# A change to a kernel

A Trainium2 kernel in Tile for eight cores. Each change is traced through the code before it is run; then its result is given, and at the end why.

## The inputs

From the reference program:

~~~python
kernel_name = 'mk_recurrent_d1_jaxref_r4_bee71b'
~~~

The reference program's inputs, by name, type and shape, before any split over the cores:

~~~text
L0_attn_x: bfloat16 [8, 512, 512]
L0_attn_W_in: bfloat16 [2048, 512]
L0_attn_conv_w: bfloat16 [1024, 1, 4]
L0_attn_conv_b: bfloat16 [1024]
L0_attn_W_x: bfloat16 [33, 1024]
L0_attn_A_log: bfloat16 [1024, 16]
L0_attn_dt_bias: bfloat16 [1024]
L0_attn_out_W: bfloat16 [512, 1024]
L0_attn_D: bfloat16 [1024]
L0_ffn_ln1_w: bfloat16 [512]
L0_ffn_ln2_w: bfloat16 [512]
L0_ffn_Wq: bfloat16 [512, 512]
L0_ffn_Wk: bfloat16 [512, 512]
L0_ffn_Wv: bfloat16 [512, 512]
L0_ffn_Wo: bfloat16 [512, 512]
L0_ffn_A: bfloat16 [512, 16]
L0_ffn_B: bfloat16 [16, 2048]
L0_ffn_W_in_base: bfloat16 [2048, 512]
L0_ffn_W_up_base: bfloat16 [2048, 512]
L0_ffn_W_down: bfloat16 [512, 2048]
~~~

## The kernel

This version passes the check below.

~~~python
import contextlib
import concourse.bass as bass
import concourse.tile as tile
from concourse import mybir
F32 = mybir.dt.float32
BF = mybir.dt.bfloat16
OP = mybir.AluOpType
ACT = mybir.ActivationFunctionType
AX = mybir.AxisListType
GROUP = [list(range(8))]
def input_shard_spec():
    return {"L0_attn_x": (("core_a", "core_b", "hbm"), None, None)}
def kernel(tc, ins, outs):
    nc = tc.nc
    out = outs[0]
    x_in = ins["L0_attn_x"]
    PE, DVE, SC, GP, SP = nc.tensor, nc.vector, nc.scalar, nc.gpsimd, nc.sync
    TC = 64
    NCH = 512 // TC
    NSTEP = NCH * 4
    with contextlib.ExitStack() as es:
        cp = es.enter_context(tc.sbuf_pool(name="cp", bufs=1))
        wp = es.enter_context(tc.sbuf_pool(name="wp", bufs=2))
        pmm = es.enter_context(tc.psum_pool(name="pmm", bufs=3))
        parg = es.enter_context(tc.psum_pool(name="parg", bufs=1))
        pyp = es.enter_context(tc.psum_pool(name="pyp", bufs=1))
        es.enter_context(tc.manual_schedule())
        pend = []
        live = [0]
        def pop1():
            n, fn, _ = pend.pop(0)
            fn()
            live[0] -= n
        def mm_tile(shape, dt=F32):
            while live[0] >= 3:
                pop1()
            live[0] += 1
            return pmm.tile(shape, dt, name="mm", tag="mm")
        def after(fn, key=None, n=1):
            pend.append((n, fn, key))
        def need(*keys):
            while any(k in keys for _, _, k in pend):
                pop1()
        def flush():
            while pend:
                pop1()
        late = []
        def half_start():
            todo = late[:]
            late.clear()
            for fn in todo:
                fn()
            flush()
        def t1k(dt=BF, shape=(128, 512)):
            return wp.tile(list(shape), dt, name="t1k", tag="t1k", bufs=4)
        def t1p():
            return wp.tile([128, 512], BF, name="t1p", tag="t1p", bufs=5)
        x_sb = cp.tile([128, 4, 512], BF, name="x_sb")
        xv = x_in[0].rearrange("(tt p) d -> p tt d", p=128)
        SP.dma_start(out=x_sb[:, 0, :], in_=xv[:, 0, :])
        cw = cp.tile([128, 8, 4], BF, name="cw")
        SC.dma_start(out=cw[:], in_=ins["L0_attn_conv_w"][:, 0, :].rearrange("(j p) k -> p j k", p=128))
        winx = cp.tile([128, 4, 1024], BF, name="winx", tag="W0")
        winz = cp.tile([128, 4, 1024], BF, name="winz", tag="W1")
        W_in = ins["L0_attn_W_in"]
        for q in range(2):
            SP.dma_start_transpose(winx[:, :, q * 512:(q + 1) * 512], W_in[q * 512:(q + 1) * 512, :])
        wx_n = cp.tile([33, 1024], BF, name="wx_n", tag="qk")
        SC.dma_start(out=wx_n[:], in_=ins["L0_attn_W_x"][:, :])
        al = wp.tile([128, 8, 16], BF, name="al", bufs=1)
        SC.dma_start(out=al[:], in_=ins["L0_attn_A_log"][:, :].rearrange("(j g) s -> g j s", g=128))
        cbm = cp.tile([128, 1024], BF, name="cbm", tag="w2")
        DVE.memset(cbm[:], 0.0)
        SC.dma_start(out=cbm[0:1, :], in_=ins["L0_attn_conv_b"][:].unsqueeze(0))
        dtb = wp.tile([128, 8], BF, name="dtb", bufs=1)
        SC.dma_start(out=dtb[:], in_=ins["L0_attn_dt_bias"][:].rearrange("(p j) -> p j", p=128))
        dcol = cp.tile([128, 8], BF, name="dcol")
        SP.dma_start(out=x_sb[:, 1:4, :], in_=xv[:, 1:4, :])
        SP.dma_start(out=dcol[:], in_=ins["L0_attn_D"][:].rearrange("(j p) -> p j", p=128))
        ln1 = cp.tile([128, 4], BF, name="ln1")
        ln2 = cp.tile([128, 4], BF, name="ln2")
        SP.dma_start(out=ln1[:], in_=ins["L0_ffn_ln1_w"][:].rearrange("(k p) -> p k", p=128))
        SP.dma_start(out=ln2[:], in_=ins["L0_ffn_ln2_w"][:].rearrange("(k p) -> p k", p=128))
        setup = cp.tile([128, 3, 128], F32, name="setup")
        identf = setup[:, 0, :]
        ident = cp.tile([128, 128], BF, name="ident")
        GP.memset(identf, 1.0)
        GP.affine_select(out=identf, in_=identf, compare_op=OP.is_equal, fill=0.0, base=0,
                         pattern=[[-1, 128]], channel_multiplier=1)
        GP.tensor_copy(ident[:], identf)
        caus = cp.tile([128, 128], BF, name="caus")
        GP.memset(caus[:], 1.0)
        GP.affine_select(out=caus[:], in_=caus[:], compare_op=OP.is_ge, fill=0.0, base=0,
                         pattern=[[1, 128]], channel_multiplier=-1)
        SC.preload_act_table_set("exp_and_others")
        ones = cp.tile([128, 128], BF, name="ones")
        DVE.memset(ones[:], 0.5)
        onesm = setup[:, 1, :]
        DVE.memset(onesm, 1.0 / 1024.0)
        xs = cp.tile([128, 8, 515], BF, name="xs", tag="B1")
        DVE.memset(xs[:, :, 0:3], 0.0)
        abuf = []
        for i in range(2):
            a = cp.tile([128, 32, TC], F32, name=f"abuf{i}")
            DVE.memset(a[:, :, 0:1], 0.0)
            abuf.append(a)
        mlo = cp.tile([128, 1], F32, name="mlo")
        DVE.tensor_reduce(mlo[:], setup[:, 0, 1::32], AX.X, OP.add)
        maskj = cp.tile([128, 8], F32, name="maskj")
        maskh = cp.tile([128, 8], BF, name="maskh")
        DVE.tensor_reduce(maskj[:], identf.rearrange("p (s j) -> p j s", j=8), AX.X, OP.add)
        DVE.tensor_scalar(maskh[:], maskj[:], 0.5, None, OP.mult)
        cmz = [cp.tile([128, 66 * 32], BF, name=f"cmz{i}") for i in range(2)]
        mv = cp.tile([128, 4, 2], F32, name="mv")
        rs = cp.tile([128, 2, 4], F32, name="rs")
        mhalf = cp.tile([128, 2, 4], F32, name="mhalf")
        DVE.memset(mhalf[:], -0.5)
        xnT = cp.tile([128, 4, 512], BF, name="xnT", tag="xnT")
        h1T = cp.tile([128, 4, 512], BF, name="h1T", tag="h1T")
        h2T = cp.tile([128, 4, 512], BF, name="h2T")
        def ln_stats(lo, hi):
            for tt in range(lo, hi):
                st = wp.tile([128, 6], F32, name="st")
                DVE.bn_stats(st[:], x_sb[:, tt, :])
                DVE.bn_aggr(mv[:, tt, :], st[:])
            DVE.tensor_scalar(rs[:, 0, lo:hi], mv[:, lo:hi, 1], 1e-5, None, OP.add)
            DVE.tensor_scalar(rs[:, 1, lo:hi], mv[:, lo:hi, 1], 1.0 + 1e-6, 1e-11, OP.mult, OP.add)
            GP.tensor_tensor(rs[:, :, lo:hi], rs[:, :, lo:hi], mhalf[:, :, lo:hi], OP.pow)
        def xn_tile(tt, w):
            xn = t1k()
            DVE.tensor_scalar(xn[:], x_sb[:, tt, :], mv[:, tt, 0:1], rs[:, w, tt:tt + 1], OP.subtract, OP.mult)
            return xn
        def xnT_tile(tt, xn):
            pt = mm_tile([128, 4, 128], BF)
            for k in range(4):
                PE.transpose(pt[:, k, :], xn[:, k * 128:(k + 1) * 128], ident[:])
            after(lambda: DVE.tensor_copy(xnT[:, :, tt * 128:(tt + 1) * 128], pt[:]), "xnT")
        cdiag = cp.tile([128, 8, 4, 128], BF, name="cdiag", tag="B2")
        cwf = cp.tile([128, 8, 4], F32, name="cwf")
        def cdiag_dve(j):
            for k in range(4):
                DVE.tensor_scalar(cdiag[:, j, k, :], ident[:], cwf[:, j, k:k + 1], None, OP.mult)
        ln_stats(0, 1)
        DVE.tensor_scalar(cwf[:], cw[:], 0.5, None, OP.mult)
        DVE.memset(cmz[0][:], 0.0)
        xn0 = xn_tile(0, 0)
        cdiag_dve(0)
        xnT_tile(0, xn0)
        flush()
        cdiag_dve(1)
        cdiag_dve(2)
        ef = setup[:, 2, :].rearrange("p (s j) -> p s j", j=8)
        SC.activation(ef.rearrange("p s j -> p j s"), al[:], ACT.Exp)
        for j in range(4, 8):
            for k in range(4):
                SC.activation(cdiag[:, j, k, :], ident[:], ACT.Copy, scale=cwf[:, j, k:k + 1])
        SC.preload_act_table_set("silu_and_others")
        efm = setup[:, 2, :]
        e3 = wp.tile([128, 3, 128], BF, name="e3", bufs=1)
        for k in range(2):
            GP.tensor_copy(e3[:, k, :], efm)
        GP.tensor_tensor(e3[:, 2, :], efm, e3[:, 0, :], OP.subtract)
        atr = cp.tile([128, 4, 8, 128], BF, name="atr")
        ad = nc.dram_tensor("a_rows", [3, 128, 128], BF)
        SP.dma_start(out=ad[:, :, :].rearrange("k g m -> g k m"), in_=e3[:])
        for r in range(4):
            SP.dma_start(out=atr[32 * r:32 * r + 3, :, :, :].rearrange("k c q m -> k c (q m)"),
                         in_=ad[:, :, :].rearrange("k (c r q) m -> r k c (q m)", c=4, r=4)[r])
        ddiag = cp.tile([128, 8, 128], BF, name="ddiag")
        dcf = cp.tile([128, 8], F32, name="dcf")
        GP.tensor_copy(dcf[:], dcol[:])
        for j in range(8):
            GP.tensor_scalar(ddiag[:, j, :], ident[:], dcf[:, j:j + 1], 0.5, OP.mult, OP.mult)
        wxT = cp.tile([128, 8, 33], BF, name="wxT")
        wrep = cp.tile([128, 2, 8, 128], BF, name="wrep", tag="na")
        for jh in range(2):
            p = mm_tile([128, 4, 128])
            for j4 in range(4):
                j = jh * 4 + j4
                for k in range(4):
                    PE.matmul(p[:, j4, :], winx[:, k, j * 128:(j + 1) * 128], xnT[:, k, 0:128],
                              start=(k == 0), stop=(k == 3))
            live[0] -= 1
            DVE.tensor_copy(xs[:, jh * 4:jh * 4 + 4, 3:131], p[:])
            if jh == 0:
                cdiag_dve(3)
                pw = mm_tile([128, 8, 34], BF)
                for k in range(8):
                    PE.transpose(pw[:, k, 0:33], wx_n[:, k * 128:(k + 1) * 128], ident[0:33, 0:33])
                DVE.tensor_copy(wxT[:], pw[:, :, 0:33])
                live[0] -= 1
        dts = wp.tile([128, 1], F32, name="dts", bufs=1)
        DVE.tensor_reduce(dts[:], dtb[:], AX.X, OP.add)
        for w in range(2):
            SC.copy(wrep[:, w, :, :].rearrange("p k (s j) -> p k s j", j=8),
                    wxT[:, :, 16 * w:16 * w + 16].unsqueeze(3).to_broadcast([128, 8, 16, 8]))
        dtm = cp.tile([128, 1], F32, name="dtm")
        acol = cp.tile([128, 128], F32, name="acol")
        def dt_consts():
            pm = mm_tile([128, 129])
            PE.matmul(pm[:, 0:1], onesm, dts[:], start=True, stop=True)
            PE.transpose(pm[:, 1:129], efm, identf)
            DVE.tensor_copy(dtm[:], pm[:, 0:1])
            DVE.tensor_scalar(acol[:], pm[:, 1:129], -1.0, None, OP.mult)
            live[0] -= 1
        ln_stats(1, 4)
        xns = [xn_tile(tt, 0) for tt in range(1, 4)]
        scratch = [nc.dram_tensor(f"xsc{c}", [8, 128, TC], BF) for c in range(NCH)]
        sz = cp.tile([128, 8, 512], BF, name="sz")
        st_ = [dict() for _ in range(4)]
        def inproj():
            need("xnT")
            for j in range(8):
                p = mm_tile([128, 384])
                for k in range(4):
                    PE.matmul(p[:], winx[:, k, j * 128:(j + 1) * 128], xnT[:, k, 128:512],
                              start=(k == 0), stop=(k == 3))
                after(lambda j=j, p=p: SC.copy(xs[:, j, 131:515], p[:]), f"xs{j // 4}")
                yield 0.8
        def zproj(lo, hi):
            need("xnT")
            for j in range(lo, hi):
                p = mm_tile([128, 512])
                for k in range(4):
                    PE.matmul(p[:], winz[:, k, j * 128:(j + 1) * 128], xnT[:, k, :],
                              start=(k == 0), stop=(k == 3))
                def c(j=j, p=p):
                    th = t1k()
                    SC.activation(th[:], p[:], ACT.Tanh, scale=0.5)
                    DVE.scalar_tensor_tensor(sz[:, j, :], th[:], 1.0, p[:], OP.add, OP.mult)
                after(c, "sz")
                yield 1.0
        def conv(P):
            xc = cp.tile([128, 8, 128], BF, name=f"xc{P}")
            st_[P]["xc"] = xc
            for jh in range(2):
                need(f"xs{jh}")
                p = mm_tile([128, 4, 128])
                for j4 in range(4):
                    j = jh * 4 + j4
                    for k in range(4):
                        PE.matmul(p[:, j4, :], cdiag[:, j, k, :], xs[:, j, P * 128 + k:P * 128 + k + 128],
                                  start=(k == 0), stop=False)
                    PE.matmul(p[:, j4, :], cbm[:, j * 128:(j + 1) * 128], ones[:], start=False, stop=True)
                def c(jh=jh, p=p):
                    pf = p[:].rearrange("p j t -> p (j t)")
                    xo = xc[:, jh * 4:jh * 4 + 4, :].rearrange("p j t -> p (j t)")
                    if P == 0:
                        SC.activation(xo, pf, ACT.Silu, scale=2.0)
                    else:
                        th = t1k()
                        SC.activation(th[:], pf, ACT.Tanh)
                        DVE.scalar_tensor_tensor(xo, th[:], 1.0, pf, OP.add, OP.mult)
                    if jh == 1:
                        for cc in range(1 if P == 0 else 2):
                            SP.dma_start(out=scratch[P * 2 + cc][:, :, :].rearrange("j g t -> g j t"),
                                         in_=xc[:, :, cc * TC:(cc + 1) * TC])
                after(c, f"xc{P}")
                yield 2.0
        def pqs(Ps):
            for P in Ps:
                need(f"xc{P}")
                xc = st_[P]["xc"]
                pq = mm_tile([128, 3, 128])
                for w in range(3):
                    for k in range(8):
                        lw = wxT[:, k, 32:33].to_broadcast([128, 128]) if w == 0 else wrep[:, w - 1, k, :]
                        PE.matmul(pq[:, w, :], lw, xc[:, k, :], start=(k == 0), stop=(k == 7))
                def c2(P=P, pq=pq, vm=None):
                    dt = wp.tile([128, 128], F32, name="dt")
                    DVE.scalar_tensor_tensor(dt[:], pq[:, 0, :], dtm[:], vm[:], OP.add, OP.max)
                    dh = wp.tile([128, 128], BF, name="dh")
                    DVE.tensor_copy(dh[:], dt[:])
                    rr = cp.tile([128, 128], BF, name=f"rr{P}")
                    DVE.scalar_tensor_tensor(rr[:], dh[:], mlo[:], dt[:], OP.mult, OP.subtract)
                    bdt = cp.tile([128, 128], BF, name=f"bdt{P}")
                    DVE.tensor_tensor(bdt[:], pq[:, 1, :], dt[:], OP.mult)
                    cb = cp.tile([128, 128], BF, name=f"cb{P}")
                    SC.copy(cb[:], pq[:, 2, :])
                    a0 = cp.tile([128, 2, 128], BF, name=f"a0{P}")
                    for cc in range(2):
                        SC.activation(a0[:, cc, :], acol[:], ACT.Exp, scale=dt[:, cc * TC:cc * TC + 1])
                    st_[P].update(rr=rr, bdt=bdt, cb=cb, a0=a0)
                    st_[P][f"done{P}"] = True
                    live[0] -= 1
                def c(P=P, pq=pq, c2=c2):
                    vm = wp.tile([128, 128], F32, name="vm")
                    DVE.tensor_scalar(vm[:], pq[:, 0, :], dtm[:], 30.0, OP.add, OP.min)
                    SC.activation(vm[:], vm[:], ACT.Exp)
                    SC.activation(vm[:], vm[:], ACT.Ln, bias=1.0)
                    late.append(lambda: c2(vm=vm))
                after(c, f"pq{P}", 0)
                yield 1.6
        us, pas, hs = {}, {}, {}
        HALF = "half"
        def uload(n):
            if n >= NSTEP:
                return
            c, pc = divmod(n, 4)
            if f"done{c // 2}" not in st_[c // 2]:
                run_until(c // 2)
            u = wp.tile([128, 32, TC], BF, name="u", bufs=4)
            SP.dma_start(out=u[:].rearrange("p g t -> p (g t)"),
                         in_=scratch[c][:, pc * 32:(pc + 1) * 32, :].rearrange("j g t -> j (g t)")
                         .unsqueeze(0).to_broadcast([16, 8, 32 * TC]))
            us[n] = u
        def umul(n, e, bs=(0, 1)):
            if n >= NSTEP:
                return
            c, pc = divmod(n, 4)
            P, cc = divmod(c, 2)
            u = us[n]
            gs = slice(pc * 32, (pc + 1) * 32)
            for b in bs:
                ub = u[:, b * 16:b * 16 + 16, :]
                e.tensor_tensor(ub, ub, st_[P]["bdt"][:, cc * TC:(cc + 1) * TC].unsqueeze(1)
                                .to_broadcast([128, 16, TC]), OP.mult)
            if c > 0 and 1 in bs:
                tmp = wp.tile([128, 32], F32, name="tmp")
                GP.tensor_tensor(tmp[:], st_[P]["a0"][:, cc, gs], hs[c - 1][:, gs, TC - 1], OP.mult)
                GP.tensor_tensor(u[:, :, 0], u[:, :, 0], tmp[:], OP.add)
        def args(n):
            if n >= NSTEP:
                return
            c, pc = divmod(n, 4)
            P, cc = divmod(c, 2)
            pas[n] = [parg.tile([128, 8, TC], F32, name=f"arg{r}") for r in range(4)]
            for q in range(8):
                for r in range(4):
                    PE.matmul(pas[n][r][:, q, :], atr[32 * r:32 * r + 3, pc, q, :],
                              st_[P]["rr"][32 * r:32 * r + 3, cc * TC:(cc + 1) * TC], start=True, stop=True)
        def exps(n, b):
            if n >= NSTEP:
                return
            a = abuf[n % 2]
            for r in (2 * b, 2 * b + 1):
                SC.activation(a[:, r * 8:r * 8 + 8, 1:TC], pas[n][r][:, :, 1:TC], ACT.Exp)
        def scan(n, b):
            c, pc = divmod(n, 4)
            if c not in hs:
                hs[c] = wp.tile([128, 128, TC], BF, name="h")
            lo = pc * 32 + b * 16
            DVE.tensor_tensor_scan(hs[c][:, lo:lo + 16, :].rearrange("p g t -> p (g t)"),
                                   abuf[n % 2][:, b * 16:b * 16 + 16, :].rearrange("p g t -> p (g t)"),
                                   us[n][:, b * 16:b * 16 + 16, :].rearrange("p g t -> p (g t)"),
                                   0.0, OP.mult, OP.add)
        def cmz_write(c):
            P, cc = divmod(c, 2)
            DVE.tensor_tensor(cmz[c % 2][:, 32:32 + 64 * 32].rearrange("p (t x) -> p t x", x=32)[:, :, 0:8],
                              st_[P]["cb"][:, cc * TC:(cc + 1) * TC].unsqueeze(2).to_broadcast([128, TC, 8]),
                              maskh[:].unsqueeze(1).to_broadcast([128, TC, 8]), OP.mult)
        def ycalc(c):
            P, cc = divmod(c, 2)
            S = st_[P]
            cz = cmz[c % 2]
            tsl = slice(cc * TC, (cc + 1) * TC)
            py = pyp.tile([128, 4, 128], F32, name="py")
            yT = wp.tile([128, 4, 128], BF, name="yT")
            h = hs[c]
            for s in range(4):
                for t4 in range(4):
                    for i in range(4):
                        t = s * 16 + i * 4 + t4
                        o = 32 + 32 * t - 8 * t4
                        PE.matmul(py[32 * i:32 * i + 32, s, :], cz[:, o:o + 32], h[:, :, t],
                                  start=(t4 == 0), stop=(t4 == 3), skip_group_check=True)
            after(lambda: SC.copy(yT[:], py[:]), f"yT{c}", 0)
            yield 1.8
            yield HALF
            need(f"yT{c}")
            p2 = mm_tile([128, TC, 8])
            for s in range(4):
                PE.matmul(p2[:, s * 16:s * 16 + 16, :].rearrange("p t j -> p (t j)"), yT[:, s, :], ident[:],
                          start=True, stop=False, skip_group_check=True)
            for j in range(8):
                PE.matmul(p2[:, :, j], ddiag[:, j, :], S["xc"][:, j, tsl], start=False, stop=True,
                          skip_group_check=True)
            szc = sz[:, :, c * TC:(c + 1) * TC]
            after(lambda: DVE.tensor_tensor(szc, p2[:].rearrange("p t j -> p j t"), szc, OP.mult), f"yg{c}")
            yield 0.7
        g2 = cp.tile([128, 4, 512], BF, name="g2", tag="xnT")
        W = {}
        def outproj(P):
            need(f"yg{2 * P}", f"yg{2 * P + 1}", f"g2{P}")
            p = mm_tile([128, 512])
            for j in range(8):
                PE.matmul(p[:], sz[:, j, P * 128:(P + 1) * 128], W["owT"][:, j, :], start=(j == 0), stop=(j == 7))
            fin = t1k()
            fo = t1k()
            DVE.scalar_tensor_tensor(fin[:], p[:], 0.5, g2[:, P, :], OP.mult, OP.mult)
            live[0] -= 1
            DVE.tensor_tensor(fo[:], fin[:], x_sb[:, P, :], OP.add)
            ev = cp.tile([128, 8, 512], BF, name="ev", tag=("W0", "W1", "B1", "B2")[P])
            with tc.collective(replica_groups=GROUP, shared_outs=[ev[:]], sems=1) as cc:
                (recv,) = cc.sems
                cc.remote_dma_broadcast_einops(ev[:], fo[:], remote_sem=recv, repeat="R p f -> S p R f")
                cc.wait_inc(recv, 16, acquire=[ev[:]])
            SP.dma_start(out=out[:, P * 128:(P + 1) * 128, :].rearrange("r p f -> p r f"), in_=ev[:])
        def load_z():
            for q in range(2):
                SP.dma_start_transpose(winz[:, :, q * 512:(q + 1) * 512], W_in[1024 + q * 512:1536 + q * 512, :])
        def load_qk(w):
            if w == 0:
                W["wqkT"] = cp.tile([128, 2, 4, 512], BF, name="wqkT", tag="C1")
            SP.dma_start_transpose(W["wqkT"][:, w, :, :], ins[("L0_ffn_Wq", "L0_ffn_Wk")[w]][:, :])
        def load_vo():
            W["wvo"] = cp.tile([128, 2, 4, 512], BF, name="wvo", tag="C2")
            SP.dma_start(out=W["wvo"][:, 0, :, :], in_=ins["L0_ffn_Wv"][:, :].rearrange("(k p) d -> p k d", p=128))
            SP.dma_start(out=W["wvo"][:, 1, :, :], in_=ins["L0_ffn_Wo"][:, :].rearrange("(k p) d -> p k d", p=128))
            W["am"] = cp.tile([128, 4, 16], BF, name="am")
            SP.dma_start(out=W["am"][:], in_=ins["L0_ffn_A"][:, :].rearrange("(k p) r -> p k r", p=128))
        def htrans():
            xh = xn_tile(0, 1)
            for tt in range(4):
                nxt = xn_tile(tt + 1, 1) if tt < 3 else None
                if tt % 2 == 0:
                    yield HALF
                pt = mm_tile([128, 4, 128], BF)
                for k in range(4):
                    PE.transpose(pt[:, k, :], xh[:, k * 128:(k + 1) * 128], ident[:])
                xh = nxt
                def c(tt=tt, pt=pt):
                    sl = slice(tt * 128, (tt + 1) * 128)
                    DVE.tensor_tensor(h1T[:, :, sl], pt[:], ln1[:].unsqueeze(2).to_broadcast([128, 4, 128]), OP.mult)
                    DVE.tensor_tensor(h2T[:, :, sl], pt[:], ln2[:].unsqueeze(2).to_broadcast([128, 4, 128]), OP.mult)
                after(c, "hT")
                yield 1.2
        w2 = cp.tile([128, 4, 256], BF, name="w2", tag="w2x")
        vw = cp.tile([128, 4, 16, 17], BF, name="vw")
        woa = wp.tile([128, 4, 4, 16], BF, name="woa", bufs=1)
        qk = [None]
        def qkproj(w):
            need("hT")
            if qk[0] is None:
                qk[0] = cp.tile([128, 2, 4, 512], BF, name="qk", tag="qk")
            for m in range(4):
                p = mm_tile([128, 512])
                for k in range(4):
                    PE.matmul(p[:], W["wqkT"][:, w, k, m * 128:(m + 1) * 128], h1T[:, k, :],
                              start=(k == 0), stop=(k == 3))
                after(lambda m=m, p=p: SC.copy(qk[0][:, w, m, :], p[:]), "qk")
                yield 1.0
        def woa_stage():
            wvo, am = W["wvo"], W["am"]
            pw = mm_tile([128, 4, 16])
            for e in range(4):
                for o in range(4):
                    PE.matmul(pw[:, e, :], wvo[:, 1, o, e * 128:(e + 1) * 128], am[:, o, :],
                              start=(o == 0), stop=(o == 3))
            GP.memset(woa[:], 0.0)
            GP.memset(vw[:, :, :, 16:17], 1.0)
            def c():
                for i in range(4):
                    SC.copy(woa[32 * i:32 * i + 32, :, i, :], pw[32 * i:32 * i + 32, :, :])
            after(c, "woa")
            yield 0.7
        def w2_stage():
            need("woa")
            for d in range(4):
                p = mm_tile([128, 4, 64])
                for e in range(4):
                    PE.matmul(p[:, e, :], W["wvo"][:, 0, e, d * 128:(d + 1) * 128],
                              woa[:, e, :, :].rearrange("p h r -> p (h r)"), start=True, stop=True)
                after(lambda d=d, p=p: SC.copy(w2[:, d, :], p[:].rearrange("p e m -> p (e m)")), "w2")
                yield 0.3
        def vw_stage():
            need("w2", "hT")
            for tt in range(4):
                p = mm_tile([128, 256])
                for k in range(4):
                    PE.matmul(p[:], h1T[:, k, tt * 128:(tt + 1) * 128], w2[:, k, :], start=(k == 0), stop=(k == 3))
                after(lambda tt=tt, p=p: SC.copy(vw[:, tt, :, 0:16], p[:].rearrange("p (h r) -> p h r", r=16)), "vw")
                yield 0.6
        scale = 1.0 / (32.0 ** 0.5)
        na_ = [None]
        def scores(i, mp, pts):
            need("qk")
            rows = slice(32 * i, 32 * i + 32)
            for kt in range(4):
                n = 512 - 128 * kt
                per = 2 if n <= 256 else 1
                for m0 in range(0, 2, per):
                    p = mm_tile([128, per, n])
                    for q in range(per):
                        m = mp * 2 + m0 + q
                        PE.matmul(p[:, q, :], qk[0][rows, 1, m, kt * 128:(kt + 1) * 128],
                                  qk[0][rows, 0, m, kt * 128:512], start=True, stop=True)
                    after(lambda p=p, m0=m0, per=per, kt=kt, n=n: SC.activation(
                        pts[:, m0:m0 + per, kt, 0:n], p[:], ACT.Exp, scale=scale), ("pt", i, mp))
                    yield 0.55
            after(lambda: DVE.tensor_tensor(
                pts[:, :, :, 0:128], pts[:, :, :, 0:128],
                caus[:].unsqueeze(1).unsqueeze(1).to_broadcast([128, 2, 4, 128]), OP.mult), ("pt", i, mp), 0)
        def pv(i, mp, pts):
            need(("pt", i, mp), "vw")
            if na_[0] is None:
                na_[0] = cp.tile([128, 4, 16, 17], F32, name="na", tag="na")
            na = na_[0]
            p = mm_tile([128, 4, 2, 17])
            for qt in range(4):
                for m in range(2):
                    for kt in range(qt + 1):
                        o = (qt - kt) * 128
                        PE.matmul(p[:, qt, m, :], pts[:, m, kt, o:o + 128], vw[:, kt, (mp * 2 + m) * 4 + i, :],
                                  start=(kt == 0), stop=(kt == qt))
            def c():
                for m in range(2):
                    DVE.tensor_copy(na[:, :, (mp * 2 + m) * 4 + i, :], p[:, :, m, :])
            after(c, "na")
            yield 1.2
        def attn_scores():
            prev = None
            for g in range(8):
                i, mp = divmod(g, 2)
                pts = cp.tile([128, 2, 4, 512], BF, name="pts", tag="C2" if g % 2 else "C1")
                yield from scores(i, mp, pts)
                if prev is not None:
                    yield from pv(*prev)
                prev = (i, mp, pts)
            yield from pv(*prev)
        rec = cp.tile([128, 4, 16], F32, name="rec")
        at = cp.tile([128, 4, 16], F32, name="at")
        md = cp.tile([128, 4, 16], BF, name="md")
        hac = cp.tile([128, 4, 16], F32, name="hac")
        mdT = cp.tile([128, 512], BF, name="mdT")
        def attn_end1():
            need("na", "hT")
            na = na_[0]
            am = W["am"]
            ha = mm_tile([128, 4, 16])
            for tt in range(4):
                for k in range(4):
                    PE.matmul(ha[:, tt, :], h2T[:, k, tt * 128:(tt + 1) * 128], am[:, k, :],
                              start=(k == 0), stop=(k == 3))
            after(lambda: SC.copy(hac[:], ha[:]), "hac")
            DVE.reciprocal(rec[:], na[:, :, :, 16])
            yield HALF
            tmps = []
            for tt in range(4):
                tmp = t1k(F32, (128, 16, 16))
                GP.tensor_tensor(tmp[:], na[:, tt, :, 0:16], rec[:, tt, :].unsqueeze(2).to_broadcast([128, 16, 16]), OP.mult)
                tmps.append(tmp)
            GP.memset(mdT[:], 0.0)
            yield HALF
            for tt in range(4):
                DVE.tensor_reduce(at[:, tt, :], tmps[tt][:].rearrange("p h r -> p r h"), AX.X, OP.add)
            SC.activation(at[:], at[:], ACT.Tanh)
            yield HALF
            need("hac")
            DVE.scalar_tensor_tensor(md[:], at[:], 0.1, hac[:], OP.mult, OP.mult)
            yield HALF
            pt = mm_tile([16, 512], BF)
            for tt in range(4):
                PE.transpose(pt[:, tt * 128:(tt + 1) * 128], md[:, tt, :], ident[:])
            after(lambda: SC.copy(mdT[0:16, :], pt[:]), "mdT")
            W["mdT"] = True
            yield 0.4
        hm = [None, None]
        def load_gu(fg):
            w = cp.tile([128, 2, 4, 512], BF, name="wgu", tag=("W0", "W1")[fg % 2])
            SP.dma_start_transpose(w[:, 0, :, :], ins["L0_ffn_W_in_base"][fg * 512:(fg + 1) * 512, :])
            SP.dma_start_transpose(w[:, 1, :, :], ins["L0_ffn_W_up_base"][fg * 512:(fg + 1) * 512, :])
            W["gu", fg] = w
        def load_bm():
            bm = cp.tile([128, 2048], BF, name="bm", tag="h1T")
            GP.memset(bm[:], 0.0)
            SP.dma_start(out=bm[0:16, :], in_=ins["L0_ffn_B"][:, :])
            W["bm"] = bm
        def load_wd(hf):
            w = cp.tile([128, 8, 512], BF, name="wd", tag=("C1", "C2")[hf])
            SP.dma_start_transpose(w[:], ins["L0_ffn_W_down"][:, hf * 1024:(hf + 1) * 1024])
            W["wd", hf] = w
        def load_ow():
            W["owT"] = cp.tile([128, 8, 512], BF, name="owT", tag="qk")
            SP.dma_start_transpose(W["owT"][:], ins["L0_attn_out_W"][:, :])
        def ffn_f(f):
            fg, f4 = divmod(f, 4)
            fs = slice(f4 * 128, (f4 + 1) * 128)
            wgu = W["gu", fg]
            if hm[f // 8] is None:
                hm[f // 8] = cp.tile([128, 8, 512], BF, name="hm", tag=("B1", "B2")[f // 8])
            up = t1p()
            pu = mm_tile([128, 512])
            for k in range(4):
                PE.matmul(pu[:], wgu[:, 1, k, fs], h2T[:, k, :], start=(k == 0), stop=(k == 3))
            after(lambda: SC.mul(up[:], pu[:], 0.5))
            yield 1.0
            need("mdT")
            pg = mm_tile([128, 512])
            for k in range(4):
                PE.matmul(pg[:], wgu[:, 0, k, fs], h2T[:, k, :], start=(k == 0), stop=False)
            PE.matmul(pg[:], W["bm"][:, f * 128:(f + 1) * 128], mdT[:], start=False, stop=True)
            def c():
                th = t1k()
                SC.activation(th[:], pg[:], ACT.Tanh, scale=0.5)
                gt = t1p()
                DVE.scalar_tensor_tensor(gt[:], th[:], 1.0, pg[:], OP.add, OP.mult)
                GP.tensor_tensor(hm[f // 8][:, f % 8, :], up[:], gt[:], OP.mult)
            after(c, "hm")
            yield 1.2
        def down(tt):
            need("hm")
            p = mm_tile([128, 512])
            for f in range(16):
                PE.matmul(p[:], hm[f // 8][:, f % 8, tt * 128:(tt + 1) * 128], W["wd", f // 8][:, f % 8, :],
                          start=(f == 0), stop=(f == 15))
                if f == 7:
                    yield 2.0
            def c():
                v = t1k()
                xn = xn_tile(tt, 0)
                DVE.tensor_tensor(v[:], p[:], xn[:], OP.add)
                th = t1k()
                SC.activation(th[:], v[:], ACT.Tanh, scale=0.5)
                DVE.scalar_tensor_tensor(g2[:, tt, :], th[:], 1.0, v[:], OP.add, OP.mult)
            after(c, f"g2{tt}")
            yield 2.0
        def call(fn, *a):
            fn(*a)
            yield 0.0
        def mark(P):
            need(f"pq{P}")
            st_[P][f"done{P}"] = True
            yield 0.0
        def background():
            yield from inproj()
            yield from conv(1)
            yield HALF
            yield from pqs([1])
            yield from zproj(0, 8)
            W["z"] = True
            yield from htrans()
            yield from conv(2)
            yield from woa_stage()
            yield from conv(3)
            yield from qkproj(0)
            yield from pqs([2, 3])
            yield from call(load_gu, 0)
            yield from w2_stage()
            yield from qkproj(1)
            yield from call(load_gu, 1)
            yield from vw_stage()
            yield from attn_scores()
            yield from call(load_bm)
            yield from attn_end1()
            yield from call(load_wd, 0)
            yield from call(load_wd, 1)
            yield from call(load_ow)
            for f in range(16):
                if f in (6, 10):
                    yield from call(load_gu, f // 4 + 1)
                yield from ffn_f(f)
            for tt in range(4):
                yield from down(tt)
                if tt < 3:
                    W["g2", tt] = True
        bg = background()
        fg = []
        debt = [0.0]
        def step1():
            src = fg[0] if fg and "z" in W else bg
            try:
                return next(src)
            except StopIteration:
                if fg and src is fg[0]:
                    fg.pop(0)
                    return 0.0
                return None
        def pull(b):
            debt[0] = min(debt[0] + b, b)
            while debt[0] > 0 and live[0] < 3:
                cst = step1()
                if cst is None:
                    return
                if cst == HALF:
                    return
                debt[0] -= cst
        def run_until(P):
            while f"done{P}" not in st_[P]:
                if f"xc{P}" and late:
                    half_start()
                    continue
                next(bg)
        for _ in conv(0):
            pass
        flush()
        SC.preload_act_table_set("natural_log_exp_and_others")
        st_[0]["done0"] = True
        for n in range(3):
            uload(n)
        SP.dma_start(out=scratch[1][:, :, :].rearrange("j g t -> g j t"), in_=st_[0]["xc"][:, :, TC:2 * TC])
        dt_consts()
        for _ in pqs([0]):
            pass
        for tt in range(1, 4):
            xnT_tile(tt, xns[tt - 1])
        flush()
        half_start()
        DVE.memset(cmz[1][:], 0.0)
        args(0)
        exps(0, 0)
        exps(0, 1)
        args(1)
        umul(0, DVE)
        BUD = 2.5
        extra = {0: load_z, 1: lambda: load_qk(0), 2: lambda: load_qk(1), 3: load_vo}
        for n in range(NSTEP):
            scan(n, 0)
            exps(n + 1, 0)
            if n == 0:
                umul(1, DVE)
            half_start()
            exps(n + 1, 1)
            umul(n + 2, GP, (0,))
            uload(n + 3)
            if n in extra:
                extra[n]()
            pull(BUD)
            scan(n, 1)
            if n % 4 == 3:
                cmz_write(n // 4)
            half_start()
            args(n + 2)
            umul(n + 2, GP, (1,))
            if n % 4 == 0 and n > 0:
                fg.append(ycalc(n // 4 - 1))
            pull(BUD)
        fg.append(ycalc(NCH - 1))
        P = 0
        while True:
            r = step1()
            while P < 3 and ("g2", P) in W:
                outproj(P)
                P += 1
            if r is None:
                break
            if r == HALF:
                half_start()
        flush()
        outproj(3)
~~~

## The check

Each version is built for the chip and then run in the instruction-level simulator with its race detector on. The run must end, and the outputs must be finite and agree with the reference within bounds. A version can fail by a data race, a semaphore race, a deadlock, NaN or inf, wrong values, a read of memory that it has not written, or a refusal by the build. The simulator fills memory that was never written with NaN and refuses most reads of bytes that still belong to an earlier tile. Tile gives a tile its slot at its first write; tiles of one tag take their slots in the order in which the code first writes them, while other ready work may be reordered; a deadlock over slots is found when the kernel is built.

## Change 1, to the kernel above

~~~diff
--- before.py
+++ after.py
@@ -28,7 +28,7 @@
         pend = []
         live = [0]
         def pop1():
-            n, fn, _ = pend.pop(0)
+            n, fn, _, _ = pend.pop(0)
             fn()
             live[0] -= n
         def mm_tile(shape, dt=F32):
@@ -36,10 +36,10 @@
                 pop1()
             live[0] += 1
             return pmm.tile(shape, dt, name="mm", tag="mm")
-        def after(fn, key=None, n=1):
-            pend.append((n, fn, key))
+        def after(fn, key=None, n=1, act=False):
+            pend.append((n, fn, key, act))
         def need(*keys):
-            while any(k in keys for _, _, k in pend):
+            while any(k in keys for _, _, k, _ in pend):
                 pop1()
         def flush():
             while pend:
@@ -215,7 +215,7 @@
                 for k in range(4):
                     PE.matmul(p[:], winx[:, k, j * 128:(j + 1) * 128], xnT[:, k, 128:512],
                               start=(k == 0), stop=(k == 3))
-                after(lambda j=j, p=p: SC.copy(xs[:, j, 131:515], p[:]), f"xs{j // 4}")
+                after(lambda j=j, p=p: SC.copy(xs[:, j, 131:515], p[:]), f"xs{j // 4}", act=True)
                 yield 0.8
         def zproj(lo, hi):
             need("xnT")
@@ -364,10 +364,12 @@
                         o = 32 + 32 * t - 8 * t4
                         PE.matmul(py[32 * i:32 * i + 32, s, :], cz[:, o:o + 32], h[:, :, t],
                                   start=(t4 == 0), stop=(t4 == 3), skip_group_check=True)
-            after(lambda: SC.copy(yT[:], py[:]), f"yT{c}", 0)
+            after(lambda: SC.copy(yT[:], py[:]), f"yT{c}", 0, act=True)
             yield 1.8
             yield HALF
-            need(f"yT{c}")
+            while "z" not in W:
+                yield HALF
+            need(f"yT{c}", "sz")
             p2 = mm_tile([128, TC, 8])
             for s in range(4):
                 PE.matmul(p2[:, s * 16:s * 16 + 16, :].rearrange("p t j -> p (t j)"), yT[:, s, :], ident[:],
@@ -438,7 +440,7 @@
                 for k in range(4):
                     PE.matmul(p[:], W["wqkT"][:, w, k, m * 128:(m + 1) * 128], h1T[:, k, :],
                               start=(k == 0), stop=(k == 3))
-                after(lambda m=m, p=p: SC.copy(qk[0][:, w, m, :], p[:]), "qk")
+                after(lambda m=m, p=p: SC.copy(qk[0][:, w, m, :], p[:]), "qk", act=True)
                 yield 1.0
         def woa_stage():
             wvo, am = W["wvo"], W["am"]
@@ -452,7 +454,7 @@
             def c():
                 for i in range(4):
                     SC.copy(woa[32 * i:32 * i + 32, :, i, :], pw[32 * i:32 * i + 32, :, :])
-            after(c, "woa")
+            after(c, "woa", act=True)
             yield 0.7
         def w2_stage():
             need("woa")
@@ -461,7 +463,7 @@
                 for e in range(4):
                     PE.matmul(p[:, e, :], W["wvo"][:, 0, e, d * 128:(d + 1) * 128],
                               woa[:, e, :, :].rearrange("p h r -> p (h r)"), start=True, stop=True)
-                after(lambda d=d, p=p: SC.copy(w2[:, d, :], p[:].rearrange("p e m -> p (e m)")), "w2")
+                after(lambda d=d, p=p: SC.copy(w2[:, d, :], p[:].rearrange("p e m -> p (e m)")), "w2", act=True)
                 yield 0.3
         def vw_stage():
             need("w2", "hT")
@@ -469,7 +471,7 @@
                 p = mm_tile([128, 256])
                 for k in range(4):
                     PE.matmul(p[:], h1T[:, k, tt * 128:(tt + 1) * 128], w2[:, k, :], start=(k == 0), stop=(k == 3))
-                after(lambda tt=tt, p=p: SC.copy(vw[:, tt, :, 0:16], p[:].rearrange("p (h r) -> p h r", r=16)), "vw")
+                after(lambda tt=tt, p=p: SC.copy(vw[:, tt, :, 0:16], p[:].rearrange("p (h r) -> p h r", r=16)), "vw", act=True)
                 yield 0.6
         scale = 1.0 / (32.0 ** 0.5)
         na_ = [None]
@@ -486,7 +488,7 @@
                         PE.matmul(p[:, q, :], qk[0][rows, 1, m, kt * 128:(kt + 1) * 128],
                                   qk[0][rows, 0, m, kt * 128:512], start=True, stop=True)
                     after(lambda p=p, m0=m0, per=per, kt=kt, n=n: SC.activation(
-                        pts[:, m0:m0 + per, kt, 0:n], p[:], ACT.Exp, scale=scale), ("pt", i, mp))
+                        pts[:, m0:m0 + per, kt, 0:n], p[:], ACT.Exp, scale=scale), ("pt", i, mp), act=True)
                     yield 0.55
             after(lambda: DVE.tensor_tensor(
                 pts[:, :, :, 0:128], pts[:, :, :, 0:128],
@@ -532,7 +534,7 @@
                 for k in range(4):
                     PE.matmul(ha[:, tt, :], h2T[:, k, tt * 128:(tt + 1) * 128], am[:, k, :],
                               start=(k == 0), stop=(k == 3))
-            after(lambda: SC.copy(hac[:], ha[:]), "hac")
+            after(lambda: SC.copy(hac[:], ha[:]), "hac", act=True)
             DVE.reciprocal(rec[:], na[:, :, :, 16])
             yield HALF
             tmps = []
@@ -552,15 +554,17 @@
             pt = mm_tile([16, 512], BF)
             for tt in range(4):
                 PE.transpose(pt[:, tt * 128:(tt + 1) * 128], md[:, tt, :], ident[:])
-            after(lambda: SC.copy(mdT[0:16, :], pt[:]), "mdT")
+            after(lambda: SC.copy(mdT[0:16, :], pt[:]), "mdT", act=True)
             W["mdT"] = True
             yield 0.4
         hm = [None, None]
-        def load_gu(fg):
-            w = cp.tile([128, 2, 4, 512], BF, name="wgu", tag=("W0", "W1")[fg % 2])
-            SP.dma_start_transpose(w[:, 0, :, :], ins["L0_ffn_W_in_base"][fg * 512:(fg + 1) * 512, :])
-            SP.dma_start_transpose(w[:, 1, :, :], ins["L0_ffn_W_up_base"][fg * 512:(fg + 1) * 512, :])
-            W["gu", fg] = w
+        def load_w(which, hf):
+            w = cp.tile([128, 4, 1024], BF, name="wgu", tag=("W0", "W1")[hf])
+            nm = ("L0_ffn_W_in_base", "L0_ffn_W_up_base")[which]
+            for q in range(2):
+                SP.dma_start_transpose(w[:, :, q * 512:(q + 1) * 512],
+                                       ins[nm][hf * 1024 + q * 512:hf * 1024 + (q + 1) * 512, :])
+            W[which, hf] = w
         def load_bm():
             bm = cp.tile([128, 2048], BF, name="bm", tag="h1T")
             GP.memset(bm[:], 0.0)
@@ -573,29 +577,30 @@
         def load_ow():
             W["owT"] = cp.tile([128, 8, 512], BF, name="owT", tag="qk")
             SP.dma_start_transpose(W["owT"][:], ins["L0_attn_out_W"][:, :])
-        def ffn_f(f):
-            fg, f4 = divmod(f, 4)
-            fs = slice(f4 * 128, (f4 + 1) * 128)
-            wgu = W["gu", fg]
+        def up_f(f):
+            need("hT")
             if hm[f // 8] is None:
                 hm[f // 8] = cp.tile([128, 8, 512], BF, name="hm", tag=("B1", "B2")[f // 8])
-            up = t1p()
+            fs = slice((f % 8) * 128, (f % 8 + 1) * 128)
             pu = mm_tile([128, 512])
             for k in range(4):
-                PE.matmul(pu[:], wgu[:, 1, k, fs], h2T[:, k, :], start=(k == 0), stop=(k == 3))
-            after(lambda: SC.mul(up[:], pu[:], 0.5))
+                PE.matmul(pu[:], W[1, f // 8][:, k, fs], h2T[:, k, :], start=(k == 0), stop=(k == 3))
+            after(lambda: SC.mul(hm[f // 8][:, f % 8, :], pu[:], 0.5), act=True)
             yield 1.0
+        def gate_f(f):
             need("mdT")
+            fs = slice((f % 8) * 128, (f % 8 + 1) * 128)
             pg = mm_tile([128, 512])
             for k in range(4):
-                PE.matmul(pg[:], wgu[:, 0, k, fs], h2T[:, k, :], start=(k == 0), stop=False)
+                PE.matmul(pg[:], W[0, f // 8][:, k, fs], h2T[:, k, :], start=(k == 0), stop=False)
             PE.matmul(pg[:], W["bm"][:, f * 128:(f + 1) * 128], mdT[:], start=False, stop=True)
             def c():
                 th = t1k()
                 SC.activation(th[:], pg[:], ACT.Tanh, scale=0.5)
                 gt = t1p()
                 DVE.scalar_tensor_tensor(gt[:], th[:], 1.0, pg[:], OP.add, OP.mult)
-                GP.tensor_tensor(hm[f // 8][:, f % 8, :], up[:], gt[:], OP.mult)
+                hf = hm[f // 8][:, f % 8, :]
+                GP.tensor_tensor(hf, hf, gt[:], OP.mult)
             after(c, "hm")
             yield 1.2
         def down(tt):
@@ -622,23 +627,24 @@
             need(f"pq{P}")
             st_[P][f"done{P}"] = True
             yield 0.0
-        def background():
+        def halves(k):
+            for _ in range(k):
+                yield HALF
+        def main_stream():
             yield from inproj()
             yield from conv(1)
             yield HALF
             yield from pqs([1])
-            yield from zproj(0, 8)
-            W["z"] = True
+            W["pq1"] = True
             yield from htrans()
             yield from conv(2)
             yield from woa_stage()
             yield from conv(3)
+            W["hmfree"] = True
             yield from qkproj(0)
             yield from pqs([2, 3])
-            yield from call(load_gu, 0)
             yield from w2_stage()
             yield from qkproj(1)
-            yield from call(load_gu, 1)
             yield from vw_stage()
             yield from attn_scores()
             yield from call(load_bm)
@@ -647,40 +653,62 @@
             yield from call(load_wd, 1)
             yield from call(load_ow)
             for f in range(16):
-                if f in (6, 10):
-                    yield from call(load_gu, f // 4 + 1)
-                yield from ffn_f(f)
+                while (0, f // 8) not in W:
+                    yield HALF
+                yield from gate_f(f)
             for tt in range(4):
                 yield from down(tt)
-                if tt < 3:
-                    W["g2", tt] = True
-        bg = background()
-        fg = []
+                W["g2", tt] = True
+        def fill_stream():
+            yield from halves(4)
+            yield from zproj(0, 8)
+            W["z"] = True
+            yield from call(load_w, 1, 0)
+            yield from halves(2)
+            yield from call(load_w, 1, 1)
+            while "hmfree" not in W:
+                yield HALF
+            yield from halves(3)
+            for f in range(16):
+                yield from up_f(f)
+                if f == 9:
+                    yield from call(load_w, 0, 0)
+            yield from halves(2)
+            yield from call(load_w, 0, 1)
+        y_streams = []
+        main, fill = main_stream(), fill_stream()
+        dead = set()
         debt = [0.0]
-        def step1():
-            src = fg[0] if fg and "z" in W else bg
-            try:
-                return next(src)
-            except StopIteration:
-                if fg and src is fg[0]:
-                    fg.pop(0)
-                    return 0.0
-                return None
         def pull(b):
             debt[0] = min(debt[0] + b, b)
-            while debt[0] > 0 and live[0] < 3:
-                cst = step1()
-                if cst is None:
+            blocked = set()
+            while debt[0] > 0:
+                src = next((g for g in y_streams + ([fill, main] if "pq1" in W and "z" not in W else [main, fill]) if id(g) not in dead and id(g) not in blocked), None)
+                if src is None:
                     return
+                if live[0] >= 3:
+                    if pend and pend[0][3]:
+                        pop1()
+                        continue
+                    return
+                try:
+                    cst = next(src)
+                except StopIteration:
+                    dead.add(id(src))
+                    keep.append(src)
+                    continue
                 if cst == HALF:
+                    blocked.add(id(src))
+                else:
+                    debt[0] -= cst
+        keep = []
+        def run_until(P):
+            for _ in range(40):
+                if f"done{P}" in st_[P]:
                     return
-                debt[0] -= cst
-        def run_until(P):
-            while f"done{P}" not in st_[P]:
-                if f"xc{P}" and late:
-                    half_start()
-                    continue
-                next(bg)
+                half_start()
+                pull(5.0)
+            raise RuntimeError("prep not reached")
         for _ in conv(0):
             pass
         flush()
@@ -703,6 +731,7 @@
         args(1)
         umul(0, DVE)
         BUD = 2.5
+        P_out = [0]
         extra = {0: load_z, 1: lambda: load_qk(0), 2: lambda: load_qk(1), 3: load_vo}
         for n in range(NSTEP):
             scan(n, 0)
@@ -723,18 +752,20 @@
             args(n + 2)
             umul(n + 2, GP, (1,))
             if n % 4 == 0 and n > 0:
-                fg.append(ycalc(n // 4 - 1))
+                y_streams.append(ycalc(n // 4 - 1))
             pull(BUD)
-        fg.append(ycalc(NCH - 1))
-        P = 0
-        while True:
-            r = step1()
-            while P < 3 and ("g2", P) in W:
-                outproj(P)
-                P += 1
-            if r is None:
-                break
-            if r == HALF:
-                half_start()
+            if n >= 29 and P_out[0] < 3 and ("g2", P_out[0]) in W:
+                outproj(P_out[0])
+                P_out[0] += 1
+        y_streams.append(ycalc(NCH - 1))
+        while any(id(g) not in dead for g in y_streams + [main, fill]):
+            half_start()
+            pull(4.0)
+            if P_out[0] < 3 and ("g2", P_out[0]) in W:
+                outproj(P_out[0])
+                P_out[0] += 1
+        while P_out[0] < 3:
+            outproj(P_out[0])
+            P_out[0] += 1
         flush()
         outproj(3)
~~~

### Trace

1. Diff hunks, in order.
- `pend` entries gain a fourth field `act`. `pop1`, `after` and `need` unpack it.
- `inproj`, `ycalc`, `qkproj`, `woa`, `w2`, `vw`, scores, `hac` and `mdT` closures get `act=True`.
- `ycalc` waits for `"z"` and needs `"sz"` (tiles `py`, `yT`, `sz`).
- `load_gu` becomes `load_w`: [128,4,1024] BF on tags W0/W1.
- `ffn_f` splits into `up_f` (writes `hm`, tags B1/B2) and `gate_f` (multiplies `hm` in place).
- `background` splits into `main_stream` and `fill_stream`. `pull` and `run_until` are rewritten.
- `outproj` may be issued from n=29 on, and from a new tail loop.

2. Tuple arity: every `pend.append` goes through `after`, which makes four fields. `pop1` and `need` unpack four, and `pend[0][3]` is `act`. `keep` is assigned after `pull` is defined but before the first call. This closes.

3. `load_w` shape: 4·1024·2 = 8192 bytes per partition, against 2·4·512·2 = 8192 before, so there is no growth. The destination `w[:, :, q*512:(q+1)*512]` with a 512-row source is the form used for `winx`. Row for f: hf·1024 + (f%8)·128 = f·128. For f=9, hf=1 and offset 128 give row 1152. `W[1, ...]` is up and `W[0, ...]` is gate, which matches their users.

4. Does W0/W1 reuse invert reads? W0 holds `winx`, then `W[1,0]` after `zproj`, then `W[0,0]` after `up_f(9)`, then `ev` P=0. `winx` is last read by `inproj`, and `inproj` yields no HALF. Before `pq1` main has priority, so fill first runs after `conv(1)`. `W[1,0]` is read for f=0..7, before the f=9 load. W1 holds `winz`, `W[1,1]`, `W[0,1]` after f=15, then `ev` P=1 after all gates. Each old reader is issued before the new writer.

5. Can main reach a consumer before its load? Half steps by hand, with BUD 2.5:
- n=0a: `inproj` 4·0.8, debt -0.7. n=0b: 3 more, -0.6. n=1a: the last 0.8, then `conv(1)` 2.0, -0.9. n=1b: 2.0, -0.4.
- n=2a: HALF in both streams (fill 1 of 4).
- n=2b: `pqs([1])`, then `pq1` is set and `htrans` yields HALF. Fill is 2 of 4.
- n=3a: fill 3 of 4, then `htrans` tt=0,1. n=3b: fill 4 of 4, then tt=2,3 and the first half of `conv(2)`.
- n=4a: `zproj` j=0 begins.

`load_z` is at n=0, before the first `pull`. `load_vo` is at n=3a, before that step's pull, and `woa_stage` comes later still. `done1` comes from `late` at the n=3b `half_start`, before `uload(8)` at n=5. `qkproj` loads are at n=1,2. Closes.

6. Could `t1k` (4 buffers) be inverted now that `zproj` and `htrans` are in different streams? `htrans` holds `xh` and `nxt` across HALF. At the n=3a flush the queue holds `pqs` closure `c`, which takes no `t1k`. At n=3b it holds `hT` closures, also none. Even one `th` beside two held tiles leaves a slot. In `attn_end1` four `tmps` fill all slots across a HALF. The other streams then are `fill`, still in its HALF yields, and `ycalc` (`SC.copy` and a DVE multiply), with no `t1k`. `zproj` must have ended by then. It has, since fill leads main between `pq1` and `z`. The old `up = t1p()` would have piled up, but `up_f` now writes `hm` directly.

7. `py` (1 buffer) and `yT` (2 buffers): can several `ycalc` streams be open? `ycalc(0)` starts at n=4b and waits for `z`. `zproj` closures are not `act`, so at most three per pull: j=0 at 4a, j=1 at 4b, then about three per pull, finishing about n=6. `ycalc(1)` starts at n=8b. The `py(0)` copy is flushed by the n=5 `half_start`. Two unread `yT` never become three, and `h` of chunk 0 is read at n=4 before chunk 2 writes it at n=8. Closes.

8. Does `ycalc` see valid `sz`? `W["z"]` is set only after all eight `zproj` yields, and `need(..., "sz")` pops every remaining closure before the in-place multiply is queued. Closes.

9. `hm` on B1/B2: `xs` and `cdiag` are last read by `conv(3)`, and `hmfree` follows it. `h2T` is complete since `htrans` precedes, and `need("hT")` pops the rest. In `gate_f`, `GP.tensor_tensor(hf, hf, gt[:], OP.mult)` reads the up value. The gate waits for `(0, f//8) in W`: half 0 appears after `up_f(9)` and half 1 after `up_f(15)`. `pend` is FIFO, so every `SC.mul` is issued before the GP multiply. The GP operands are SBUF only; PSUM `pg` is read by ScalarE and VectorE, as the Trainium skill's PSUM access table requires.

10. Does `ev` P=2 (tag B1) overwrite `hm[0]` while `down(3)` still needs it? Resuming after `down(2)` sets `("g2", 2)` and runs on in the same `next` through `down(3)` f=0..7, to the yield at f==7. All `hm[0]` reads are issued before `outproj(2)`. `outproj(3)` on B2 follows the loop. The larger pull of 4.0 only delays `outproj`. Its inputs `yg0..yg5` are issued: `ycalc(5)` is appended at n=24 and y streams have first priority. `yg7` is issued before `outproj(3)`, because the loop drains every generator. `bm`, `owT`, `wd`, `pts` and `g2` keep their order in main, and `g2` follows all `xnT` readers.

11. PSUM `mm`: can the three slots run over with `act` pops? After `pqs([2,3])` live is 2 until `late` runs. `w2_stage` tiles use the third slot, are popped, and are taken again. This needs slots to come from a free pool rather than a ring. The passing code's old order `pq1`, then `zproj` tiles, also put more than two later tiles before `c2`. Total 3+4+1 = 8 banks. `mm_tile` never pops an empty `pend`: at most two `pq` tiles or one `down` tile lack an entry. `vm` has 2 buffers for two held tiles.

12. Termination: if live is 3 with a non-`act` head, `pull` returns and the next `half_start` flushes. Main waits on fill's loads, fill waits on `hmfree` from main before those, and `ycalc` waits on `z`, so there is no cycle. `run_until(2)` at n=13 and `run_until(3)` at n=21, if called, have 40 rounds of 5.0, far above even roughly 30 units left. No generator calls `pull`, so none is re-entered.

13. Weighing: no slot is written before its old readers are issued, and no value is read before it is produced. The riskiest access is the in-place `hm` multiply with `ev` later on B1; it closes by the FIFO `pend` and `if f == 7: yield 2.0`. Remaining doubt is a slot inversion under a slightly different interleaving. The forecast is a pass.

Verdict before the run: it passes the check (chance of passing: 80 in 100).

### Result

The version passed the check.

## Why change 1 passed

A near version deadlocked:

~~~text
concourse.bass_interp.DeadlockException: Deadlock detected!
Tile yT_1906 (needed by I-1976, InstTensorCopy from kernel.py::367) is waiting for a slot of tag 'yT' (without tag= or offset=, a tile's tag is its name) of pool 'wp' (bufs=2); all of that tag's slots are held by yT_1488, yT_978.
Tile mm_1987 (needed by I-1988, InstMatmult from kernel.py::488) is waiting for a slot of tag 'mm' (without tag= or offset=, a tile's tag is its name) of pool 'pmm' (bufs=3); all of that tag's slots are held by mm_1971, mm_1983, mm_1985.
[cut]
~~~

From that version to this one:

~~~diff
--- before.py
+++ after.py
@@ -636,4 +636,5 @@
             yield HALF
             yield from pqs([1])
+            W["pq1"] = True
             yield from htrans()
             yield from conv(2)
@@ -683,5 +684,5 @@
             blocked = set()
             while debt[0] > 0:
-                src = next((g for g in y_streams + [main, fill] if id(g) not in dead and id(g) not in blocked), None)
+                src = next((g for g in y_streams + ([fill, main] if "pq1" in W and "z" not in W else [main, fill]) if id(g) not in dead and id(g) not in blocked), None)
                 if src is None:
                     return
~~~

The weak place is `yT`, with two slots. Each `ycalc` queues `SC.copy(yT[:], py[:])`, then waits at `while "z" not in W` before the matmuls that read that tile. The streams are appended at n=4, 8 and 12, so `z` must be set before the third copy is issued.

The selector `[fill, main] if "pq1" in W and "z" not in W` ensures it. By hand, `pq1` is set in the second half of n=2, `zproj` j=0 runs in the first half of n=4, j=7 in the second half of n=5, and `z` follows in that same pull. `ycalc(0)` can then issue its matmuls from the first half of n=6.

The near version always tries `main` before `fill`. By the same count, `fill` gets three of its four HALF yields, then `main` takes every budget that the `ycalc` streams leave, because it yields no HALF from `conv(2)` through `attn_scores`. `z` stays unset, and the third `yT_1906` finds both slots held by `yT_1488` and `yT_978`, whose readers come later in the code. The `mm` tile that waits in a matmul fits `scores`: ScalarE, which must empty the `mm` tiles, is likely stuck behind the copy. The deciding rule is in the code (`bufs=2`, first writes in code order, and `tc.manual_schedule()`, under which each engine issues its instructions in the order written); the message confirms the held slots.

On a chip. No chip run of this version is shown, and a pass in the simulator leaves that open.

The trace in hindsight. The forecast was right. Step 7 decided it: it asks whether several open `ycalc` streams can hold `yT`, and puts the end of `zproj` at about n=6, before the third stream at n=12. Step 6 supplies the cause, "fill leads main between `pq1` and `z`". Two schedule counts are false, though neither changes the verdict. Step 5 gives n=3b tt=2,3 and half of `conv(2)`, but in n=3a the `pq` tile and two `htrans` tiles bring live to 3 with a non-`act` head, so that pull returns. The HALF before tt=2 therefore falls in n=3b and parks main there. Step 7 then puts only j=0 in n=4a and j=1 in n=4b, but n=4a issues j=0 to 2 and n=4b issues j=3, so `zproj` ends in the second half of n=5. Step 13 ranks the in-place `hm` multiply as riskiest, whereas the near version broke at `yT`. Step 12's "roughly 30 units left" is an estimate, not a count. Step 11 rests on slots being freed out of order, which no printed line shows. The pass settles, for the build and simulator, the doubts over slot inversion in `mm`, `t1k` and W0/W1.

To carry over. When a consumer coroutine parks after its producer has queued a write to a small pool, and waits on a flag set by a lower-priority coroutine, count by hand when that flag is set against when the pool's next tile beyond `bufs` is first written.
